# Layer-0 expert phase: scratch buffers merged into one tensor, expert indices loaded in groups, waits rearranged between the Vector, Tensor, Scalar and Sync engines

A Trainium2 kernel in raw Bass, reviewed for correctness before it was run.

## The reference

~~~python
import numpy as np
import jax
import jax.numpy as jnp
def _softmax(x, axis=-1):
    return jax.nn.softmax(x, axis=axis)
def _gelu(x):
    return jax.nn.gelu(x, approximate=True)
def _silu(x):
    return jax.nn.silu(x)
def _sigmoid(x):
    return jax.nn.sigmoid(x)
def _layernorm(x, axis=-1, eps=1e-05):
    m = jnp.mean(x, axis=axis, keepdims=True)
    v = jnp.var(x, axis=axis, keepdims=True)
    return (x - m) / jnp.sqrt(v + eps)
def _scatter_add(tgt, idx, src, axis=0):
    return tgt.at[idx].add(src)
def _segment_sum(src, seg, n):
    return jax.ops.segment_sum(src, seg, n)
kernel_name = 'mk_recurrent_d2_jaxref_r8_3ac51d'
def setup_inputs(seed: int=0):
    np.random.seed(seed)
    _w = jnp.asarray
    def _L0_attn_setup():
        import jax, jax.numpy as jnp
        import numpy as np
        import math
        DK = 128
        key = jax.random.key(seed)
        k1, k2 = jax.random.split(key)
        x = jax.random.normal(k1, (4, 256, 128), dtype=jnp.float32)
        W = jax.random.normal(k2, (128, 3 * DK), dtype=jnp.float32) * (1.0 / math.sqrt(128))
        b = jnp.zeros((3 * DK,), dtype=jnp.float32)
        return {'x': x, 'W': W, 'b': b}
    _L0_attn_in = _L0_attn_setup()
    def _L0_ffn_setup():
        import jax, jax.numpy as jnp
        import numpy as np
        from jax.scipy.linalg import expm
        D = 128
        E = 6
        K = 2
        H = 2 * D
        A4 = 4 * D
        NROT = 4
        LN_EPS = 1e-05
        def _xavier(key, shape):
            fan_in, fan_out = (shape[-2], shape[-1])
            lim = np.sqrt(6.0 / (fan_in + fan_out))
            return jax.random.uniform(key, shape, jnp.float32, -lim, lim)
        def _layernorm(x, g, b):
            mu = jnp.mean(x, axis=-1, keepdims=True)
            var = jnp.var(x, axis=-1, keepdims=True)
            return (x - mu) * jax.lax.rsqrt(var + LN_EPS) * g + b
        def _moe(xn, gate_w, gate_b, ew1, eb1, ew2, eb2):
            logits = xn @ gate_w + gate_b
            tw, ti = jax.lax.top_k(logits, K)
            tw = jax.nn.softmax(tw, axis=-1)
            w_full = jnp.sum(tw[..., None] * jax.nn.one_hot(ti, E, dtype=tw.dtype), axis=-2)
            h = jax.nn.gelu(jnp.einsum('bsd,edh->besh', xn, ew1) + eb1[None, :, None, :], approximate=False)
            eo = jnp.einsum('besh,ehd->besd', h, ew2) + eb2[None, :, None, :]
            return jnp.einsum('bse,besd->bsd', w_full, eo)
        def _rotate(x, gens):
            for i in range(NROT):
                x = x @ expm(gens[i])
            return x
        key = jax.random.key(seed)
        ks = jax.random.split(key, 16)
        x = jax.random.normal(ks[0], (4, 256, D), jnp.float32)
        gens_raw = _xavier(ks[1], (NROT, D, D))
        gens = 0.5 * (gens_raw - jnp.swapaxes(gens_raw, -1, -2))
        return {'x': x, 'ln_g': jnp.ones((D,), jnp.float32), 'ln_b': jnp.zeros((D,), jnp.float32), 'aw1': _xavier(ks[2], (D, A4)), 'ab1': jnp.zeros((A4,), jnp.float32), 'aw2': _xavier(ks[3], (A4, D)), 'ab2': jnp.zeros((D,), jnp.float32), 'gate_w': _xavier(ks[4], (D, E)), 'gate_b': jnp.zeros((E,), jnp.float32), 'ew1': _xavier(ks[5], (E, D, H)), 'eb1': jnp.zeros((E, H), jnp.float32), 'ew2': _xavier(ks[6], (E, H, D)), 'eb2': jnp.zeros((E, D), jnp.float32), 'gens': gens, 'gc_w': _xavier(ks[7], (2 * D, 1)), 'gc_b': jnp.zeros((1,), jnp.float32)}
    _L0_ffn_in = _L0_ffn_setup()
    def _L1_attn_setup():
        import jax, jax.numpy as jnp
        import numpy as np
        HEADS = 8
        K_SIZE = 64
        key = jax.random.key(seed)
        k1, k2, k3, k4 = jax.random.split(key, 4)
        B, C, D = (4, 256, 128)
        return {'x': jax.random.normal(k1, (B, C, D), dtype=jnp.float32), 'Mq': jax.random.normal(k2, (D, HEADS * K_SIZE), dtype=jnp.float32) * 0.02, 'Mk': jax.random.normal(k3, (D, HEADS * K_SIZE), dtype=jnp.float32) * 0.02, 'Mv': jax.random.normal(k4, (D, 128), dtype=jnp.float32) * 0.02}
    _L1_attn_in = _L1_attn_setup()
    def _L1_ffn_setup():
        import jax, jax.numpy as jnp
        import numpy as np
        B, T, D, H, E = (4, 256, 128, 512, 8)
        key = jax.random.key(seed)
        ks = jax.random.split(key, 7)
        x = jax.random.normal(ks[0], (B, T, D), dtype=jnp.float32)
        Wg = jax.random.normal(ks[1], (D, E), dtype=jnp.float32) / np.sqrt(D)
        bg = jax.random.normal(ks[2], (E,), dtype=jnp.float32) * 0.01
        W1 = jax.random.normal(ks[3], (E, D, H), dtype=jnp.float32) / np.sqrt(D)
        b1 = jax.random.normal(ks[4], (E, H), dtype=jnp.float32) * 0.01
        W2 = jax.random.normal(ks[5], (E, H, D), dtype=jnp.float32) / np.sqrt(H)
        b2 = jax.random.normal(ks[6], (E, D), dtype=jnp.float32) * 0.01
        return {'x': x, 'Wg': Wg, 'bg': bg, 'W1': W1, 'b1': b1, 'W2': W2, 'b2': b2}
    _L1_ffn_in = _L1_ffn_setup()
    _d = {'L0_attn_x': _L0_attn_in['x'], 'L0_attn_W': _L0_attn_in['W'], 'L0_attn_b': _L0_attn_in['b'], 'L0_ffn_ln_g': _L0_ffn_in['ln_g'], 'L0_ffn_ln_b': _L0_ffn_in['ln_b'], 'L0_ffn_aw1': _L0_ffn_in['aw1'], 'L0_ffn_ab1': _L0_ffn_in['ab1'], 'L0_ffn_aw2': _L0_ffn_in['aw2'], 'L0_ffn_ab2': _L0_ffn_in['ab2'], 'L0_ffn_gate_w': _L0_ffn_in['gate_w'], 'L0_ffn_gate_b': _L0_ffn_in['gate_b'], 'L0_ffn_ew1': _L0_ffn_in['ew1'], 'L0_ffn_eb1': _L0_ffn_in['eb1'], 'L0_ffn_ew2': _L0_ffn_in['ew2'], 'L0_ffn_eb2': _L0_ffn_in['eb2'], 'L0_ffn_gens': _L0_ffn_in['gens'], 'L0_ffn_gc_w': _L0_ffn_in['gc_w'], 'L0_ffn_gc_b': _L0_ffn_in['gc_b'], 'L1_attn_Mq': _L1_attn_in['Mq'], 'L1_attn_Mk': _L1_attn_in['Mk'], 'L1_attn_Mv': _L1_attn_in['Mv'], 'L1_ffn_Wg': _L1_ffn_in['Wg'], 'L1_ffn_bg': _L1_ffn_in['bg'], 'L1_ffn_W1': _L1_ffn_in['W1'], 'L1_ffn_b1': _L1_ffn_in['b1'], 'L1_ffn_W2': _L1_ffn_in['W2'], 'L1_ffn_b2': _L1_ffn_in['b2']}
    _x0 = _d['L0_attn_x']
    _d['L0_attn_x'] = jax.random.normal(jax.random.fold_in(jax.random.key(seed), 1), (8, 512, 128), dtype=_x0.dtype)
    del _x0
    return _d
def reference(L0_attn_x, L0_attn_W, L0_attn_b, L0_ffn_ln_g, L0_ffn_ln_b, L0_ffn_aw1, L0_ffn_ab1, L0_ffn_aw2, L0_ffn_ab2, L0_ffn_gate_w, L0_ffn_gate_b, L0_ffn_ew1, L0_ffn_eb1, L0_ffn_ew2, L0_ffn_eb2, L0_ffn_gens, L0_ffn_gc_w, L0_ffn_gc_b, L1_attn_Mq, L1_attn_Mk, L1_attn_Mv, L1_ffn_Wg, L1_ffn_bg, L1_ffn_W1, L1_ffn_b1, L1_ffn_W2, L1_ffn_b2):
    def _L0_attn_ref(x, W, b):
        import jax, jax.numpy as jnp
        import numpy as np
        import math
        DK = 128
        qkv = jnp.einsum('btc,cd->btd', x, W) + b
        q, k, v = jnp.split(qkv, 3, axis=-1)
        scale = 1.0 / math.sqrt(DK)
        weights = jnp.einsum('btc,bTc->btT', q, k) * scale
        T = weights.shape[-1]
        mask = jnp.tril(jnp.ones((T, T), dtype=jnp.float32))
        logits = jnp.where(mask == 0, jnp.float32(-9000000000000000.0), weights)
        attention = jax.nn.softmax(logits, axis=-1)
        values = jnp.einsum('btT,bTc->btc', attention, v)
        return values
    def _L0_ffn_ref(x, ln_g, ln_b, aw1, ab1, aw2, ab2, gate_w, gate_b, ew1, eb1, ew2, eb2, gens, gc_w, gc_b):
        import jax, jax.numpy as jnp
        import numpy as np
        from jax.scipy.linalg import expm
        D = 128
        E = 6
        K = 2
        H = 2 * D
        A4 = 4 * D
        NROT = 4
        LN_EPS = 1e-05
        def _xavier(key, shape):
            fan_in, fan_out = (shape[-2], shape[-1])
            lim = np.sqrt(6.0 / (fan_in + fan_out))
            return jax.random.uniform(key, shape, jnp.float32, -lim, lim)
        def _layernorm(x, g, b):
            mu = jnp.mean(x, axis=-1, keepdims=True)
            var = jnp.var(x, axis=-1, keepdims=True)
            return (x - mu) * jax.lax.rsqrt(var + LN_EPS) * g + b
        def _moe(xn, gate_w, gate_b, ew1, eb1, ew2, eb2):
            logits = xn @ gate_w + gate_b
            tw, ti = jax.lax.top_k(logits, K)
            tw = jax.nn.softmax(tw, axis=-1)
            w_full = jnp.sum(tw[..., None] * jax.nn.one_hot(ti, E, dtype=tw.dtype), axis=-2)
            h = jax.nn.gelu(jnp.einsum('bsd,edh->besh', xn, ew1) + eb1[None, :, None, :], approximate=False)
            eo = jnp.einsum('besh,ehd->besd', h, ew2) + eb2[None, :, None, :]
            return jnp.einsum('bse,besd->bsd', w_full, eo)
        def _rotate(x, gens):
            for i in range(NROT):
                x = x @ expm(gens[i])
            return x
        residual = x
        xn = _layernorm(x, ln_g, ln_b)
        abel = jax.nn.gelu(xn @ aw1 + ab1, approximate=False) @ aw2 + ab2
        nonabel = _rotate(_moe(xn, gate_w, gate_b, ew1, eb1, ew2, eb2), gens)
        combined = jnp.concatenate([abel, nonabel], axis=-1)
        gate = jax.nn.sigmoid(combined @ gc_w + gc_b)
        mixed = abel * (1.0 - gate) + nonabel * gate
        return residual + mixed
    def _L1_attn_ref(x, Mq, Mk, Mv):
        import jax, jax.numpy as jnp
        import numpy as np
        HEADS = 8
        K_SIZE = 64
        B, C, _ = x.shape
        H, K = (HEADS, K_SIZE)
        V = Mv.shape[1] // H
        q = (x @ Mq).reshape(B, H, C, K)
        k = (x @ Mk).reshape(B, H, C, K)
        v = (x @ Mv).reshape(B, H, C, V)
        scores = jnp.einsum('bhqk,bhck->bhqc', q, k).reshape(B * H, C, C)
        att = jax.nn.softmax(scores / jnp.sqrt(jnp.float32(K)), axis=1)
        att4 = att.reshape(B, C, H, C)
        out = jnp.einsum('bqhc,bhcd->bqhd', att4, v)
        return out.reshape(B, C, H * V)
    def _L1_ffn_ref(x, Wg, bg, W1, b1, W2, b2):
        import jax, jax.numpy as jnp
        import numpy as np
        B, T, D, H, E = (4, 256, 128, 512, 8)
        gate_scores = x @ Wg + bg
        top1 = jnp.argmax(gate_scores, axis=-1)
        onehot = jax.nn.one_hot(top1, Wg.shape[-1], dtype=x.dtype)
        h = jax.nn.relu(jnp.einsum('btd,edh->beth', x, W1) + b1[None, :, None, :])
        y = jnp.einsum('beth,ehd->betd', h, W2) + b2[None, :, None, :]
        out = jnp.einsum('betd,bte->btd', y, onehot)
        return out
    x = L0_attn_x
    xn = _layernorm(x, axis=-1)
    s = _L0_attn_ref(xn, L0_attn_W, L0_attn_b)
    g = _silu(_L0_ffn_ref(xn, L0_ffn_ln_g, L0_ffn_ln_b, L0_ffn_aw1, L0_ffn_ab1, L0_ffn_aw2, L0_ffn_ab2, L0_ffn_gate_w, L0_ffn_gate_b, L0_ffn_ew1, L0_ffn_eb1, L0_ffn_ew2, L0_ffn_eb2, L0_ffn_gens, L0_ffn_gc_w, L0_ffn_gc_b))
    x = x + s * g
    xn = _layernorm(x, axis=-1)
    s = _L1_attn_ref(xn, L1_attn_Mq, L1_attn_Mk, L1_attn_Mv)
    g = _silu(_L1_ffn_ref(xn, L1_ffn_Wg, L1_ffn_bg, L1_ffn_W1, L1_ffn_b1, L1_ffn_W2, L1_ffn_b2))
    x = x + s * g
    return x
_drawn_inputs = setup_inputs
def setup_inputs(seed=0):
    import zlib
    import numpy as np
    out = dict(_drawn_inputs(seed))
    spreads = {'L0_attn_b': (0.0, 0.1),
     'L0_ffn_ln_g': (1.0, 0.6),
     'L0_ffn_ln_b': (0.0, 0.8),
     'L0_ffn_ab1': (0.0, 0.8),
     'L0_ffn_ab2': (0.0, 0.8),
     'L0_ffn_gate_b': (0.0, 0.8),
     'L0_ffn_eb1': (0.0, 0.8),
     'L0_ffn_eb2': (0.0, 0.8)}
    factors = {'L0_ffn_gc_w': 3.356,
     'L1_attn_Mq': 8.0,
     'L1_attn_Mk': 8.0,
     'L1_attn_Mv': 8.0,
     'L1_ffn_Wg': 8.0,
     'L1_ffn_bg': 8.0,
     'L1_ffn_W1': 8.0,
     'L1_ffn_b1': 44.624,
     'L1_ffn_W2': 8.0,
     'L1_ffn_b2': 200.0}
    for name, (base, spread) in spreads.items():
        noise = np.random.default_rng([zlib.crc32(name.encode()), seed]).standard_normal(out[name].shape)
        drawn = base * np.exp(spread * noise) if base else spread * noise
        out[name] = jnp.asarray(drawn.astype(out[name].dtype))
    for name, factor in factors.items():
        out[name] = (out[name] * factor).astype(out[name].dtype)
    return out
~~~

## The kernel before

This version passed the check below.

Parts that the change does not touch are left out, as marked.

~~~python
import itertools
from contextlib import ExitStack
import concourse.bass as bass
from concourse import mybir
F32 = mybir.dt.float32
F32R = mybir.dt.float32r
ALU = mybir.AluOpType
ACT = mybir.ActivationFunctionType
AX = mybir.AxisListType
P = 128
EPS = 1e-5
BIG = 3.0e38
TAYLOR = 12
SQUARE = 4
def recurrent_d2_kernel(nc, x, W, b, ln_g, ln_b, aw1, ab1, aw2, ab2, gate_w, gate_b, ew1, eb1, ew2, eb2,
                        gens, gc_w, gc_b, Mq, Mk, Mv, Wg, bg, W1, b1, W2, b2, out):
    B, T, D = x.shape
    TT = T // P
    NT = B * TT
    AC = aw1.shape[1] // P
    E0, H0 = ew1.shape[0], ew1.shape[2]
    EC = H0 // P
    E1, H1 = W1.shape[0], W1.shape[2]
    HC = H1 // P
    G = gens.shape[0]
    HEADS = 8
    KS = Mq.shape[1] // HEADS
    HT = T // HEADS
    VD = D // HEADS
    SC0 = float(D) ** -0.5
    SC1 = float(KS) ** -0.5
    NB = NT + E1 - 1
    NTH = NT // 2
    NBH = 2 * NTH + E0 - 1
    NB0 = 2 * NBH
    DX = D + 1
# ... lines 37 to 39 left out
    ROWS = ROW_B1 + E1 * HC
    with ExitStack() as ctx:
        def sb(name, shape, dt=F32):
            return ctx.enter_context(nc.sbuf_tensor(name, shape, dt))
        early = ctx.enter_context(ExitStack())
        def sbe(name, shape, dt=F32):
            return early.enter_context(nc.sbuf_tensor(name, shape, dt))
        def sem(name):
            return ctx.enter_context(nc.semaphore(name))
# ... lines 49 to 67 left out
        x_half, y_half = ([nc.dram_tensor(f"{n}_half{h}", [NBH * P, w], F32).ap() for h in range(2)]
                          for n, w in (("x", D), ("y", DX)))
        x_sorted = nc.dram_tensor("x_sorted", [NB * P, D], F32).ap()
        y_sorted = nc.dram_tensor("y_sorted", [NB * P, D], F32).ap()
# ... lines 72 to 106 left out
        NXG = 4
# ... lines 108 to 117 left out
        banks = ctx.enter_context(nc.psum_tensor("bank", [P, 8, T], F32))
# ... lines 119 to 134 left out
        N_LD, N_LATE = 16 * 9, 16 * 7
# ... lines 136 to 193 left out
        N_CST = 6 + E1
# ... lines 195 to 227 left out
        def sbf(name, shape, dt=F32):
            return first.enter_context(nc.sbuf_tensor(name, shape, dt))
# ... lines 230 to 236 left out
        VBANK = (7, 3)
# ... lines 238 to 328 left out
        ROUNDS = 2
        assert ROUNDS * (B - 2) == TAYLOR
        TURNED, SQUARED = TAYLOR, TAYLOR + 1
        e_done = lambda r: r + 1 if r <= SQUARED else SQUARED + 1 + 2 * (r - SQUARED)
        LAST = SQUARED + SQUARE + G - 1
        def phase1(eng, batch):
            for bt in range(B - 2):
                batch(bt, bt % 2, True, {1: [bt * ROUNDS], 8: [bt * ROUNDS + 1]})
# ... lines 337 to 342 left out
        def _(pe):
# ... lines 344 to 387 left out
            def turn_weights(q):
# ... lines 389 to 399 left out
                mm.then_inc(wt_mm, 1)
            def gate(bt, at):
                pe.wait_ge(a_x2T, bt + 2)
                pe.wait_ge(ld_gt, 32)
# ... lines 404 to 414 left out
            def batch(bt, par, more, rounds):
# ... lines 416 to 492 left out
                after(9)
                if not more:
                    turn_weights(3)
                values(3)
# ... lines 497 to 516 left out
        def _(act):
# ... lines 518 to 536 left out
            def batch(bt, par, more, rounds):
# ... lines 538 to 543 left out
                for t in range(TT):
# ... lines 545 to 547 left out
                    act.activation(pr[t % 2][:, 0:(t + 1) * P], psum[4 + t % 2][:, 0:(t + 1) * P], ACT.Exp,
                                   bias=nm0[:, t % 2:t % 2 + 1], scale=1.0,
                                   accum_out=z0[:, t % 2:t % 2 + 1]).then_inc(a_p, 1)
                    if t == 1 and more:
                        store_xT(bt + 1, 1 - par)
                    if t == 2:
# ... lines 554 to 564 left out
        def _(dve):
# ... lines 566 to 571 left out
            dve.sem_inc(a_os, 2)
            groups = lambda a: a.rearrange("p (g d) -> p g d", g=G)
            def norm(bt, par):
                dve.wait_ge(r1_ok, bt + 1)
# ... lines 576 to 580 left out
            def store_round(r, bank):
                dve.wait_ge(e_mm, r + 2)
                if not isinstance(r, int) or r < TURNED:
                    dve.scalar_tensor_tensor(gE[:, :, :], groups(psum[bank][:, :]), coef[:, bass.ds(r, 1)],
                                             ident[:, :].unsqueeze(1).broadcast_to([P, G, D]),
# ... lines 586 to 594 left out
            def step(ins):
                ins.then_inc(a_c, 1)
                n_c[0] += 1
                dve.wait_ge(a_c, n_c[0])
            def store_gate(bt, at):
                dve.wait_ge(a_lgm, max(bt + 1, 2))
                dve.wait_ge(ld_gt, 32)
                dve.tensor_tensor(lg_all[:, bt * TT:(bt + 1) * TT, :],
                                  psum[2][:, at:at + TT * E0].rearrange("p (t e) -> p t e", t=TT),
                                  gate_row[:, :].unsqueeze(1).broadcast_to([P, TT, E0]), ALU.add).then_inc(a_lg, 1)
            over_e = lambda a: a.unsqueeze(2).broadcast_to([P, NTH, E0])
            over_t = lambda a: a.unsqueeze(2).broadcast_to([P, E0, NTH])
            flat0 = lambda a: a[:, :, :].rearrange("p e t -> p (e t)")
            def best(scores, m, oh):
                step(dve.tensor_reduce(m[:, :], scores, AX.X, ALU.max))
                step(dve.tensor_tensor(tie[:, :, :], scores, over_e(m[:, :]), ALU.is_equal))
                step(dve.tensor_tensor(tie[:, :, :], tie[:, :, :], rev[:, 0:1, 0:E0].broadcast_to([P, NTH, E0]), ALU.mult))
                step(dve.tensor_reduce(mt[:, :], tie[:, :, :], AX.X, ALU.max))
                step(dve.tensor_tensor(oh, tie[:, :, :], over_e(mt[:, :]), ALU.is_equal))
            def picks(h):
# ... lines 615 to 638 left out
            def slots(h):
# ... lines 640 to 648 left out
                last.then_inc(a_sl, 1)
                step(dve.tensor_tensor(leb0[:, :, :], end0[:, :].unsqueeze(1).broadcast_to([P, NBH, E0]),
                                       blk_no[:, 0:NBH].unsqueeze(2).broadcast_to([P, NBH, E0]), ALU.is_le))
                step(dve.tensor_reduce(exf0[:, :], leb0[:, :, :], AX.X, ALU.add))
                step(dve.tensor_scalar(exf0[:, :], exf0[:, :], float(E0 - 1), None, ALU.min))
                dve.tensor_copy(ex0[:, h * NBH:(h + 1) * NBH], exf0[:, :]).then_inc(a_ex, 1)
            def weight_sums():
                dve.wait_ge(ld_w, N_LD)
# ... lines 657 to 684 left out
            def batch(bt, par, more, rounds):
                def after(i):
                    for r in rounds.get(i, []):
                        store_round(r, 0 if i == 1 else 1)
                if more:
                    norm(bt + 1, 1 - par)
                if bt + 2 < B:
                    dve.wait_ge(ld_x[bt + 2], 16)
                    statistics(dve, bt + 2, par, lambda t: x_all[:, (bt + 2) * TT + t, :])
                after(1)
                dve.wait_ge(a_qkv, bt * 3 + 3)
                dve.tensor_tensor(va[par][:, :, :], psum[2][:, :].rearrange("p (t d) -> p t d", t=TT),
                                  bv_bc[:, :].unsqueeze(1).broadcast_to([P, TT, D]), ALU.add).then_inc(a_v, 1)
                def top(t):
# ... lines 699 to 703 left out
                    dve.wait_ge(a_p, bt * TT + t + 1)
                    dve.tensor_reduce(nm0[:, t % 2:t % 2 + 1], s[:, 0:(t + 1) * P], AX.X, ALU.max,
                                      negate=True).then_inc(a_mx, 1)
                def store_turned(t):
# ... lines 708 to 724 left out
                after(5)
                if not more:
                    store_weights(0)
                top(3)
                if routes:
                    first_blocks(h)
                after(7)
                if not more:
                    store_weights(1)
                store_turned(2)
                after(8)
                if not more:
                    store_weights(2)
                store_turned(3)
# ... lines 739 to 745 left out
                if bt == 1:
                    weight_sums()
                if not more:
                    store_weights(3)
            for bt in range(B - 2):
                batch(bt, bt % 2, True, {1: [bt * ROUNDS], 8: [bt * ROUNDS + 1]})
            last_two(batch)
            dve.wait_ge(r_ev, G - 1)
            dve.tensor_tensor(scr[:, 0, :], rot, gc_bc[:, 1, :], ALU.mult).then_inc(r_ev, 1)
            dve.wait_ge(r_ev, G)
            dve.tensor_reduce(rotx[:, D:DX], scr[:, 0, :], AX.X, ALU.add).then_inc(r_ev, 1)
            for q in (0, 2):
                dve.wait_ge(r_mm, 1 + q)
                dve.tensor_copy(w_e2[:, 3 * q:3 * q + 3, :],
                                psum[4 + q][:, 0:3 * DX].rearrange("p (i d) -> p i d", i=3)).then_inc(w_ok, 1)
            for q in range(2):
                dve.wait_ge(r_mm, 5 + q)
                dve.tensor_tensor(b2x[:, 3 * q:3 * q + 3, :],
                                  psum[2 - q][:, 0:3 * DX].rearrange("p (i d) -> p i d", i=3),
                                  ab2_bc[:, :].unsqueeze(1).broadcast_to([P, 3, DX]), ALU.subtract).then_inc(w_ok, 1)
        first.close()
        NY, NW, LEAD = 4, 3, 3
        NU = 3
        CT = B * AC
        MBANK = (5, 6)
        ABANKS = ((4, 7), (5, 6))
        xgT0 = [sbe(f"xgT0{i}", [P, P]) for i in range(2)]
        wst0 = [sbe(f"wst0{i}", [P, H0]) for i in range(NW)]
        hT0 = [sbe(f"hT0{i}", [P, H0]) for i in range(NW)]
        ys0 = [sbe(f"ys0{i}", [P, DX]) for i in range(NY)]
        yg_first = sbe("yg_first", [P, 2 * NTH * DX])
        yg_half = [a.rearrange("p (t w d) -> p t w d", t=NTH, w=2) for a in (yg_first[:, :], pool_xy[:, :])]
        hid = [sbe(f"hid{i}", [P, T]) for i in range(NU)]
        rr = [sbe(f"rr{i}", [P, TT, D]) for i in range(2)]
        tanh_r = sbe("tanh_r", [P, TT, D])
        gz, gz2, gt, og, gw1, gw2 = (sbe(n, [P, TT]) for n in ("gz", "gz2", "gt", "og", "gw1", "gw2"))
        sc3, tie3 = (sbe(n, [P, TT, E1]) for n in ("sc3", "tie3"))
        mm3, mt3, ve3, r3 = (sbe(n, [P, TT]) for n in ("mm3", "mt3", "ve3", "r3"))
        bn3 = sbe("bn3", [P, TT, 6])
        mv3 = sbe("mv3", [P, TT, 2])
        mq_ok = sem("mq_ok")
        o_ld = [sem(f"o_ld{i}") for i in range(NXG)]
        o_T = sem("o_T")
        o_Ts = sem("o_Ts")
        o_w = sem("o_w")
        o_up = sem("o_up")
        o_h = sem("o_h")
        o_dn = sem("o_dn")
        o_y = sem("o_y")
        o_st = [sem(f"o_st{i}") for i in range(NY)]
        f_th = sem("f_th")
        f_w = sem("f_w")
        f_xa = sem("f_xa")
# ... lines 799 to 803 left out
        f_gz = sem("f_gz")
        f_gt = sem("f_gt")
        f_og = sem("f_og")
        f_u = sem("f_u")
        f_r0 = sem("f_r0")
        f_r = sem("f_r")
        f_tr = sem("f_tr")
        f_q = sem("f_q")
        f_x1 = sem("f_x1")
        f_v3 = sem("f_v3")
        f_r3 = sem("f_r3")
        f_xs3 = sem("f_xs3")
        f_T3 = sem("f_T3")
        f_Ts3 = sem("f_Ts3")
        f_lg3 = sem("f_lg3")
        f_s3 = sem("f_s3")
        f_oh3 = sem("f_oh3")
        in_half = lambda h, t: yg_half[h][:, t % NTH, :, :]
        @blk.gpsimd
        def _(pool):
            pool.wait_ge(ld_late, N_LATE)
            pool.tensor_scalar(mq[:, :], mq[:, :], SC1, None, ALU.mult).then_inc(mq_ok, 1)
            pool.wait_ge(ld_w, N_LD)
            for bt in range(B):
                part = xn_all[:, bt * TT:(bt + 1) * TT, :]
                pool.tensor_tensor(part, part, ab2_bc[:, 0:D].unsqueeze(1).broadcast_to([P, TT, D]), ALU.add)\
                    .then_inc(f_xa, 1)
            def gather(g):
                h = g // NTH
                for w, slot_w in enumerate((slot1, slot2)):
                    pool.indirect_dma_start(
                        out=yg_half[h][:, g % NTH, w, :], out_offset=None, in_=y_half[h],
                        in_offset=bass.IndirectOffsetOnAxis(ap=slot_w[:, g:g + 1], axis=0)).then_inc(f_yg[g // TT], 16)
            def stored(blocks):
                for j in range(NY):
                    pool.wait_ge(o_st[j], 16 * ((blocks - 1 - j) // NY + 1))
            stored(NBH)
            for g in range(NTH):
                gather(g)
            pool.wait_ge(t_sc0[1], 16 * 2 * NTH)
            stored(NB0)
            def residual(bt):
                pool.wait_ge(f_u, bt + 1)
                pool.wait_ge(f_xa, bt + 1)
                pool.tensor_tensor(rr[bt % 2][:, :, :], rr[bt % 2][:, :, :], xn_all[:, bt * TT:(bt + 1) * TT, :], ALU.add)\
                    .then_inc(f_r0, 1)
            def new_x(bt):
                pool.wait_ge(f_q, bt + 1)
                xb = x_all[:, bt * TT:(bt + 1) * TT, :]
                pool.tensor_tensor(xb, xb, rr[bt % 2][:, :, :], ALU.add).then_inc(f_x1, 1)
            def power(bt):
                pool.wait_ge(f_v3, bt + 1)
                pool.tensor_tensor(r3[:, :], ve3[:, :], half_neg[:, 0:TT], ALU.pow).then_inc(f_r3, 1)
            for bt in range(B + 2):
                if 2 <= bt:
                    new_x(bt - 2)
                if 1 <= bt <= B:
                    residual(bt - 1)
                if 2 <= bt:
                    power(bt - 2)
                if bt < 6:
                    for g in range(NTH + (0, 4, 7, 10, 12, 14)[bt], NTH + (4, 7, 10, 12, 14, 16)[bt]):
                        gather(g)
        @blk.tensor
        def _(pe):
            pe.wait_ge(a_os, B * TT + 2)
            pe.wait_ge(a_ex, 2)
            def turn_rows(k):
                pe.wait_ge(o_ld[k % NXG], 16 * (k // NXG + 1))
                if k:
                    pe.wait_ge(o_Ts, k)
                pe.transpose(psum[3][:, 0:P], xg0[k % NXG][:, :], ident[:, :]).then_inc(o_T, 1)
            def expert_up(k):
                pe.wait_ge(o_Ts, k + 1)
                pe.wait_ge(o_w, k + 1)
                if k == 1:
                    pe.wait_ge(w_ok, 6)
                if k > 1:
                    pe.wait_ge(o_h, k - 1)
                for c in range(EC):
                    mm = pe.matmul(psum[k % 2][:, c * P:(c + 1) * P], wst0[k % NW][:, c * P:(c + 1) * P], xgT0[k % 2][:, :],
                                   start=True, stop=True)
                mm.then_inc(o_up, 1)
            def expert_down(k):
                e = pe.value_load(ex0[0:1, k:k + 1], min_val=0, max_val=E0 - 1)
                pe.wait_ge(o_h, k + 1)
                if k > 1:
                    pe.wait_ge(o_y, k - 1)
                for c in range(EC):
                    mm = pe.matmul(psum[MBANK[k % 2]][:, 0:DX], hT0[k % NW][:, c * P:(c + 1) * P],
                                   w_e2[:, bass.ds(e * EC + c, 1), :].rearrange("p a d -> p (a d)"),
                                   start=(c == 0), stop=(c == EC - 1))
                mm.then_inc(o_dn, 1)
            for i in range(NB0 + LEAD):
                if i < NB0:
                    turn_rows(i)
                if 0 <= i - 1 < NB0:
                    expert_up(i - 1)
                if i >= LEAD:
                    expert_down(i - LEAD)
            def up(c):
                bt, n = c // AC, c % AC
                if c == 0:
                    pe.wait_ge(o_h, NB0)
                if c >= NU:
                    pe.wait_ge(f_h, c - NU + 1)
                pe.matmul(psum[c % NU][:, :], w_u1[:, n * P:(n + 1) * P], xn2T[:, bt * T:(bt + 1) * T],
                          start=True, stop=True).then_inc(f_up, 1)
            def down(c):
                bt, n = c // AC, c % AC
                a, b_ = (psum[i] for i in ABANKS[bt % 2])
                pe.wait_ge(f_h, c + 1)
                if n == 0 and bt == 1:
                    pe.wait_ge(o_y, NB0)
                if n == 0 and bt > 1:
                    pe.wait_ge(f_u, bt - 1)
                    pe.wait_ge(f_gz, bt - 1)
                for t in range(TT):
                    dst = a[:, t * DX:(t + 1) * DX] if t < 3 else b_[:, 0:DX]
                    mm = pe.matmul(dst, hid[c % NU][:, t * P:(t + 1) * P], w_a2[:, n, :],
                                   start=(n == 0 and t in (0, 3)), stop=(n == AC - 1), skip_group_check=True)
                mm.then_inc(f_dn, 1)
            def next_T(bt):
                pe.wait_ge(f_xs3, bt + 1)
                pe.wait_ge(f_s3, bt) if bt else pe.wait_ge(o_Ts, NB0)
                for t in range(TT):
                    mm = pe.transpose(psum[3][:, t * P:(t + 1) * P], xn_all[:, bt * TT + t, :], ident[:, :])
# ... lines 931 to 939 left out
            up(0)
            up(1)
            for c in range(CT):
                bt, n = c // AC, c % AC
                if c + 2 < CT:
                    up(c + 2)
                if n == 0 and bt > 2:
                    next_T(bt - 3)
                down(c)
                if n == 1 and bt > 2:
                    next_scores(bt - 3)
            for bt in range(B - 3, B):
                next_T(bt)
                next_scores(bt)
        @blk.scalar
        def _(act):
            act.wait_ge(a_dmr, 2)
            act.activation(th[:, :], dm[:, :], ACT.Tanh, scale=0.5).then_inc(f_th, 1)
            act.wait_ge(a_ex, 2)
            for k in range(NB0):
                e = act.value_load(ex0[0:1, k:k + 1], min_val=0, max_val=E0 - 1)
                act.wait_ge(o_up, k + 1)
                if k >= NW:
                    act.wait_ge(o_dn, k - NW + 1)
                for c in range(EC):
                    ins = act.activation(hT0[k % NW][:, c * P:(c + 1) * P], psum[k % 2][:, c * P:(c + 1) * P], ACT.Gelu,
                                         bias=cols[:, bass.ds(e * EC + (ROW_EB1 + c), 1)], scale=1.0)
                ins.then_inc(o_h, 1)
            def gelu(c):
                act.wait_ge(f_up, c + 1)
                if c >= NU:
                    act.wait_ge(f_dn, c - NU + 1)
                act.activation(hid[c % NU][:, :], psum[c % NU][:, :], ACT.Gelu, bias=col(ROW_AB1 + c % AC), scale=1.0)\
                    .then_inc(f_h, 1)
            def gate_tanh(bt):
                act.wait_ge(f_gz, bt + 1)
                act.wait_ge(aux_ok, 3)
                act.activation(gt[:, :], gz[:, :], ACT.Tanh, bias=gcb_half[:, 0:1], scale=0.5).then_inc(f_gt, 1)
            def first_part(bt):
# ... lines 979 to 982 left out
                for t in range(TT):
                    src = a[:, t * DX:t * DX + D] if t < 3 else b_[:, 0:D]
                    ins = act.activation(rr[bt % 2][:, t, :], src, ACT.Copy, scale=og[:, t:t + 1])
                ins.then_inc(f_u, 1)
            def silu_tanh(bt):
                act.wait_ge(f_r, bt + 1)
                if bt:
                    act.wait_ge(f_q, bt)
                act.activation(tanh_r[:, :, :], rr[bt % 2][:, :, :], ACT.Tanh, scale=0.5).then_inc(f_tr, 1)
            def next_store(bt):
                act.wait_ge(f_T3, bt + 1)
# ... lines 994 to 1003 left out
                gelu(bt * AC + 3)
                if bt:
                    silu_tanh(bt - 1)
                if bt + 1 < B:
                    gelu(bt * AC + 4)
            gate_tanh(B - 1)
            first_part(B - 1)
            next_store(B - 3)
            silu_tanh(B - 1)
            next_store(B - 2)
            next_store(B - 1)
        @blk.vector
        def _(dve):
            n_c = [0]
            def step(ins):
                ins.then_inc(f_c, 1)
                n_c[0] += 1
                dve.wait_ge(f_c, n_c[0])
            dve.wait_ge(a_ex, 2)
            dve.wait_ge(ld_w, N_LD)
            dve.wait_ge(w_ok, 6)
            def copy_weight(k):
                e = dve.value_load(ex0[0:1, k:k + 1], min_val=0, max_val=E0 - 1)
                if k >= NW:
                    dve.wait_ge(o_up, k - NW + 1)
                dve.tensor_copy(wst0[k % NW][:, :], w_e1[:, bass.ds(e, 1), :].rearrange("p a h -> p (a h)")).then_inc(o_w, 1)
            def store_turned(k):
                dve.wait_ge(o_T, k + 1)
                if k > 1:
                    dve.wait_ge(o_up, k - 1)
                dve.tensor_scalar(xgT0[k % 2][:, :], psum[3][:, 0:P], col(ROW_G), col(ROW_LB), ALU.mult, ALU.add)\
                   .then_inc(o_Ts, 1)
            def finish_block(k):
                e = dve.value_load(ex0[0:1, k:k + 1], min_val=0, max_val=E0 - 1)
                dve.wait_ge(o_dn, k + 1)
                if k >= NY:
                    dve.wait_ge(o_st[k % NY], 16 * (k // NY))
                dve.tensor_tensor(ys0[k % NY][:, :], psum[MBANK[k % 2]][:, 0:DX],
                                  b2x[:, bass.ds(e, 1), :].rearrange("p a d -> p (a d)"), ALU.add).then_inc(o_y, 1)
            copy_weight(0)
            for i in range(NB0 + LEAD):
                if i < NB0:
                    store_turned(i)
                if i + 1 < NB0:
                    copy_weight(i + 1)
                if i >= LEAD:
                    finish_block(i - LEAD)
            dve.wait_ge(f_th, 1)
            dve.tensor_scalar(w2t[:, :], th[:, :], 0.5, 0.5, ALU.mult, ALU.add)
            step(dve.tensor_scalar(w1t[:, :], th[:, :], -0.5, 0.5, ALU.mult, ALU.add))
            def gate_sums(bt):
                tiles = slice(bt * TT, (bt + 1) * TT)
                half = yg_half[bt * TT // NTH][:, bt * TT % NTH:bt * TT % NTH + TT, :, D]
                a, b_ = (psum[i] for i in ABANKS[bt % 2])
                dve.wait_ge(f_yg[bt], 16 * 2 * TT)
                dve.tensor_tensor(gz[:, :], half[:, :, 0], w1t[:, tiles], ALU.mult)
                step(dve.tensor_tensor(gz2[:, :], half[:, :, 1], w2t[:, tiles], ALU.mult))
                step(dve.tensor_tensor(gz[:, :], gz[:, :], gz2[:, :], ALU.add))
                dve.wait_ge(f_dn, (bt + 1) * AC)
                dve.tensor_tensor(gz[:, 0:3], gz[:, 0:3], a[:, 0:3 * DX].rearrange("p (t d) -> p t d", t=3)[:, :, D], ALU.add)
# ... lines 1064 to 1073 left out
            def mix(bt):
                r = rr[bt % 2]
                dve.wait_ge(f_r0, bt + 1)
                for t in range(TT):
# ... lines 1078 to 1084 left out
            def finish(bt):
                r = rr[bt % 2]
                dve.wait_ge(f_tr, bt + 1)
                step(dve.scalar_tensor_tensor(r[:, :, :], tanh_r[:, :, :], 1.0, r[:, :, :], ALU.add, ALU.mult))
                dve.scalar_tensor_tensor(r[:, :, :], r[:, :, :], 0.5, s_all[:, bt * TT:(bt + 1) * TT, :],
                                         ALU.mult, ALU.mult).then_inc(f_q, 1)
# ... lines 1091 to 1105 left out
            def next_route(bt):
                d3 = lambda a: a.unsqueeze(2).broadcast_to([P, TT, E1])
                dve.wait_ge(f_lg3, bt + 1)
                dve.tensor_tensor(sc3[:, :, :], psum[3][:, 0:TT * E1].rearrange("p (t e) -> p t e", t=TT),
                                  bg_row[:, :].unsqueeze(1).broadcast_to([P, TT, E1]), ALU.add).then_inc(f_s3, 1)
                dve.wait_ge(f_s3, bt + 1)
                step(dve.tensor_reduce(mm3[:, :], sc3[:, :, :], AX.X, ALU.max))
                step(dve.tensor_tensor(tie3[:, :, :], sc3[:, :, :], d3(mm3[:, :]), ALU.is_equal))
                step(dve.tensor_tensor(tie3[:, :, :], tie3[:, :, :], rev[:, :, :], ALU.mult))
                step(dve.tensor_reduce(mt3[:, :], tie3[:, :, :], AX.X, ALU.max))
                dve.tensor_tensor(oh_all[:, bt * TT:(bt + 1) * TT, :], tie3[:, :, :], d3(mt3[:, :]), ALU.is_equal)\
                   .then_inc(f_oh3, 1)
# ... lines 1118 to 1121 left out
                    finish(bt - 2)
                if bt <= B:
                    gate_scales(bt - 1)
                if 2 <= bt <= B + 1:
                    next_stats(bt - 2)
                if 3 <= bt:
                    next_route(bt - 3)
                if 2 <= bt <= B + 1:
                    next_norm(bt - 2)
                if bt <= B:
                    mix(bt - 1)
        @blk.sync
        def _(sp):
            def load(k):
                if k in (0, NBH):
                    sp.wait_ge(t_sc0[k // NBH], 16 * 2 * NTH)
                if k >= NXG:
                    sp.wait_ge(o_T, k - NXG + 1)
                sp.dma_start(xg0[k % NXG][:, :], x_half[k // NBH][k % NBH * P:(k % NBH + 1) * P, :]).then_inc(o_ld[k % NXG], 16)
            def store(k):
                sp.wait_ge(o_y, k + 1)
                sp.dma_start(y_half[k // NBH][k % NBH * P:(k % NBH + 1) * P, :], ys0[k % NY][:, :]).then_inc(o_st[k % NY], 16)
            sp.wait_ge(a_ex, 1)
            for k in range(NXG - 1):
                load(k)
            for i in range(NB0 + LEAD):
                if i + NXG - 1 < NB0:
                    load(i + NXG - 1)
                if i >= LEAD:
                    store(i - LEAD)
        early.close()
        b2_bc = sb("b2_bc", [P, E1, D])
        cnt = sb("cnt", [P, E1])
        nblk, end, beg = (sb(n, [P, E1]) for n in ("nblk", "end", "beg"))
        slot_f = sb("slot_f", [P, NT])
        slot = sb("slot", [P, NT], mybir.dt.uint32)
        ex_f = sb("ex_f", [P, NB])
        ex = sb("ex", [P, NB], mybir.dt.int32)
        ld_b = sem("ld_b")
        t_rs = sem("t_rs")
        t_mm = sem("t_mm")
# ... lines 1163 to 1166 left out
        ST = HEADS * TT
        SH = ST // 2
        HH = HEADS // 2
        TH = T // 2
        IT = HH * TT
        GEN = IT // 2
        LAG = 4
        SLOTS = 6
        PB = 2 * SLOTS
# ... lines 1176 to 1178 left out
        pb = [sb(f"pb{i}", [P, T]) for i in range(PB)]
        view = lambda i, a, n: pb[i][:, a * n * E1:(a + 1) * n * E1]
        run, off = (view(PB - 1, a, NT).rearrange("p (e t) -> p e t", e=E1) for a in range(2))
        gtk, reset = (view(PB - 2, a, NT).rearrange("p (e t) -> p e t", e=E1) for a in range(2))
# ... lines 1183 to 1185 left out
        s1 = sb("s1", [P, NT, D])
        part = lambda a, n: xn_all[:, a:a + n, :]
        row = lambda a, n=1: part(a, n).rearrange("p a d -> p (a d)")
        xg, xgT, ys = ([row(a), row(a + 1)] for a in (0, 2, 4))
        wst, hT = ([row(a, HC), row(a + HC, HC)] for a in (6, 6 + 2 * HC))
        yg, th3, ob = (part(i * TT, TT) for i in range(3))
        slot_b = sb("slot_b", [P, TT], mybir.dt.uint32)
        n_s = sem("n_s")
        n_mx = sem("n_mx")
# ... lines 1195 to 1217 left out
        PROJ, VAL, TURN = range(3)
        MIXED = {1: (PROJ, 0), 3: (PROJ, 1), 4: (PROJ, 2), 5: (TURN, 0), 7: (PROJ, 3), 8: (PROJ, 4), 9: (VAL, 0),
                 11: (PROJ, 5), 12: (PROJ, 6), 13: (PROJ, 7), 15: (TURN, 1)}
        FIRST_USES = 1 + HEADS
        uses = itertools.count(FIRST_USES)
        use_no = {(bt, i): next(uses) for bt in range(B) for i, (what, num) in MIXED.items()
                  if not (what == TURN and num == 0 and bt == 0) and not (what != TURN and bt == B - 1)}
        LAST_USE = next(uses)
        mixed_bank = lambda u: psum[4 + u % 2] if u < FIRST_USES else psum[6]
        values_in = lambda bt: 1 if bt == 0 else use_no[bt - 1, 9] + 1
        pairs_in = lambda bt: FIRST_USES if bt == 0 else use_no[bt - 1, 13] + 1
        turn_use = lambda g: LAST_USE if g == 2 * B - 1 else use_no[(g // 2, 15) if g % 2 == 0 else (g // 2 + 1, 5)]
        score_banks = lambda k: 2 * (k % 3)
        PLAIN, SUMS = range(2)
        BEFORE = 4
        GATHER_AT = (3, SH + 3)
        SUM_AT = (5, GEN + 5)
        LOAD = -2
        XT, UP, DN = range(3)
        up_part = lambda par, c: psum[((0, 1), (2, 4))[c // 2][par]][:, c % 2 * P:(c % 2 + 1) * P]
        def blocks(eng, make):
            def step(i, par):
                for d in (LOAD, XT, UP, DN):
                    if not isinstance(i, int) or 0 <= i - d < NB:
                        make(d, i - d, (par - d) % 2)
            make(LOAD, 0, 0)
            make(LOAD, 1, 1)
            for i in range(4):
                step(i, i % 2)
            with eng.Fori(2, NB // 2 - 1) as half:
                for par in range(2):
                    step(half * 2 + par, par)
            for i in range(NB // 2 * 2 - 2, NB + DN):
                step(i, i % 2)
        def layer1(eng, body, make=None, enter=None, leave=None):
            for bt in range(BEFORE):
                body(bt, PLAIN, False)
            if make:
                eng.wait_ge(t_ex, 1)
                if enter:
                    enter()
                blocks(eng, make)
                if leave:
                    leave()
# ... lines 1262 to 1264 left out
        def _(pool):
# ... lines 1266 to 1282 left out
            def body(bt, kind, last):
                for n in range(ST):
                    if isinstance(bt, int) and bt < BEFORE:
                        if bt == 0 and n == 0:
                            pool.wait_ge(t_slot, 1)
                        now = bt * ST + n
                        for g in range(min(now * 3 // 8, NT), min((now + 1) * 3 // 8, NT)):
                            pool.indirect_dma_start(
                                out=x_sorted, out_offset=bass.IndirectOffsetOnAxis(ap=slot[:, g:g + 1], axis=0),
                                in_=xn_all[:, g, :], in_offset=None).then_inc(t_sc, 16)
                    if kind == SUMS and n in (2, ST // 2 + 2):
                        pool.wait_ge(g_sl, (bt - 4) * 2 + n // (ST // 2) + 1)
                    if n % 2 == 0:
# ... lines 1296 to 1301 left out
                        pool.tensor_tensor(vs[s][:, :, :],
# ... lines 1303 to 1305 left out
                                           ALU.mult).then_inc(n_vs, 1)
                    if kind == SUMS and n in (0, ST // 2):
                        k = (bt - 4) * 2 + n // (ST // 2)
                        if n == 0:
# ... lines 1310 to 1313 left out
                    t = n % SH - GATHER_AT[0]
                    if kind == SUMS and 0 <= t < TT:
                        pool.indirect_dma_start(
                            out=yg[:, t, :], out_offset=None, in_=y_sorted,
                            in_offset=bass.IndirectOffsetOnAxis(ap=slot_b[:, t:t + 1], axis=0)).then_inc(g_y, 16)
                    if kind == SUMS and 0 <= n % SH - 2 * SUM_AT[0] - 1 < 3 and not (last and n > SH):
                        sum_up((bt - 4) * 2 + n // SH, n % SH - 2 * SUM_AT[0] - 1)
            def make(stage, k, par):
                if stage == XT:
                    e = pool.value_load(ex[0:1, bass.ds(k, 1)], min_val=0, max_val=E1 - 1)
                    pool.wait_ge(m_up, k + 1)
                    pool.tensor_copy(wst[par][:, :], w_1[:, bass.ds(e, 1), :].rearrange("p a h -> p (a h)"))\
# ... lines 1326 to 1332 left out
        def _(pe):
# ... lines 1334 to 1345 left out
            def v_part(bank, bt):
                for j in range(TT):
                    at = bt * T + j * P
                    mm = pe.matmul(bank[:, j * P:(j + 1) * P], xn2T[:, at:at + P], mv[:, :], start=True, stop=True)
                mm.then_inc(mb_full, 1)
            def turn_heads(bank, g):
# ... lines 1352 to 1355 left out
            def value(k):
# ... lines 1357 to 1361 left out
                for ab in range(2):
                    at = (ab * 2 + i // TT % 2) * P
                    for c in range(TT):
                        mm = pe.matmul(bank[c * 2 * VD:(c + 1) * 2 * VD, at:at + P],
                                       vs[k % SLOTS][:, ab, c * 2 * VD:(c + 1) * 2 * VD],
                                       pb[k % SLOTS * 2 + ab][:, c * P:(c + 1) * P],
                                       start=(i % GEN == 0 and ab == 0), stop=(i % TT == TT - 1), skip_group_check=True)
                mm.then_inc(n_av, 1)
            def score(k):
# ... lines 1371 to 1399 left out
            def body(bt, kind, last):
                for i in range(0, IT, 2):
# ... lines 1402 to 1408 left out
                    mixed(bt, i + 1)
            def expert(k):
                return pe.value_load(ex[0:1, bass.ds(k, 1)], min_val=0, max_val=E1 - 1)
            def make(stage, k, par):
                if stage == XT:
# ... lines 1414 to 1650 left out
_INS = ['L0_attn_x', 'L0_attn_W', 'L0_attn_b', 'L0_ffn_ln_g', 'L0_ffn_ln_b', 'L0_ffn_aw1', 'L0_ffn_ab1', 'L0_ffn_aw2',
# ... lines 1652 to 1654 left out
_OUTS = [((8, 512, 128), 'float32')]
def kernel(**inputs):
# ... lines 1657 to 1662 left out
    for name in _INS:
        a = _np.ascontiguousarray(inputs[name])
        arrays[f"in_{name}_dram"] = a
        args.append(nc.dram_tensor(f"in_{name}_dram", a.shape, _mybir.dt.from_np(a.dtype), kind="ExternalInput").ap())
    for i, (shape, dtype) in enumerate(_OUTS):
        dt = _mybir.dt.from_np(_np.dtype(dtype))
        args.append(nc.dram_tensor(f"out_{i}_dram", shape, dt, kind="ExternalOutput").ap())
# ... lines 1670 to 1674 left out
~~~

## The change

The change shortens the per-block overhead of the layer-0 expert loop. Expert numbers are read into registers eight at a time by `expert_reader`, and only once the half of `ex0` they come from is ready. Waits on the Vector engine that other waits already imply are dropped, and the output ring `ys0` grows from four to six slots, with its reuse guard moved to the Sync engine's `load`. To save SBUF, `rr` and `tanh_r` share the tensor `turns` with `xgT0`, `wst0` and `hT0`, which are dead by then.

~~~diff
--- before.py
+++ after.py
@@ -763,22 +763,24 @@
                 dve.tensor_tensor(b2x[:, 3 * q:3 * q + 3, :],
                                   psum[2 - q][:, 0:3 * DX].rearrange("p (i d) -> p i d", i=3),
                                   ab2_bc[:, :].unsqueeze(1).broadcast_to([P, 3, DX]), ALU.subtract).then_inc(w_ok, 1)
         first.close()
-        NY, NW, LEAD = 4, 3, 3
+        NY, NW, LEAD = 6, 3, 3
         NU = 3
         CT = B * AC
         MBANK = (5, 6)
         ABANKS = ((4, 7), (5, 6))
-        xgT0 = [sbe(f"xgT0{i}", [P, P]) for i in range(2)]
-        wst0 = [sbe(f"wst0{i}", [P, H0]) for i in range(NW)]
-        hT0 = [sbe(f"hT0{i}", [P, H0]) for i in range(NW)]
+        turns = sbe("turns", [P, 2 * P + 2 * NW * H0])
+        take = lambda at, n: turns[:, at:at + n]
+        xgT0 = [take(i * P, P) for i in range(2)]
+        wst0 = [take(2 * P + i * H0, H0) for i in range(NW)]
+        hT0 = [take(2 * P + (NW + i) * H0, H0) for i in range(NW)]
         ys0 = [sbe(f"ys0{i}", [P, DX]) for i in range(NY)]
         yg_first = sbe("yg_first", [P, 2 * NTH * DX])
         yg_half = [a.rearrange("p (t w d) -> p t w d", t=NTH, w=2) for a in (yg_first[:, :], pool_xy[:, :])]
         hid = [sbe(f"hid{i}", [P, T]) for i in range(NU)]
-        rr = [sbe(f"rr{i}", [P, TT, D]) for i in range(2)]
-        tanh_r = sbe("tanh_r", [P, TT, D])
+        rr = [take(i * T, T).rearrange("p (t d) -> p t d", t=TT) for i in range(2)]
+        tanh_r = take(2 * T, T).rearrange("p (t d) -> p t d", t=TT)
         gz, gz2, gt, og, gw1, gw2 = (sbe(n, [P, TT]) for n in ("gz", "gz2", "gt", "og", "gw1", "gw2"))
         sc3, tie3 = (sbe(n, [P, TT, E1]) for n in ("sc3", "tie3"))
         mm3, mt3, ve3, r3 = (sbe(n, [P, TT]) for n in ("mm3", "mt3", "ve3", "r3"))
         bn3 = sbe("bn3", [P, TT, 6])
@@ -818,8 +820,21 @@
         f_lg3 = sem("f_lg3")
         f_s3 = sem("f_s3")
         f_oh3 = sem("f_oh3")
         in_half = lambda h, t: yg_half[h][:, t % NTH, :, :]
+        GROUP = 8
+        def expert_reader(eng, which):
+            known = {}
+            def expert(k):
+                if k < NB0 and k not in known:
+                    eng.wait_ge(a_ex, k // NBH + 1)
+                    to = min(k + GROUP, (k // NBH + 1) * NBH)
+                    _, found = nc.values_load_multi_w_load_instructions(
+                        ex0[0:1, k:to], engines=[which], min_val=0, max_val=E0 - 1,
+                        skip_runtime_bounds_check_because="the table is clipped to the number of experts")
+                    known.update(zip(range(k, to), found))
+                return known.get(k)
+            return expert
         @blk.gpsimd
         def _(pool):
             pool.wait_ge(ld_late, N_LATE)
             pool.tensor_scalar(mq[:, :], mq[:, :], SC1, None, ALU.mult).then_inc(mq_ok, 1)
@@ -866,9 +881,9 @@
                         gather(g)
         @blk.tensor
         def _(pe):
             pe.wait_ge(a_os, B * TT + 2)
-            pe.wait_ge(a_ex, 2)
+            expert = expert_reader(pe, mybir.EngineType.PE)
             def turn_rows(k):
                 pe.wait_ge(o_ld[k % NXG], 16 * (k // NXG + 1))
                 if k:
                     pe.wait_ge(o_Ts, k)
@@ -884,9 +899,9 @@
                     mm = pe.matmul(psum[k % 2][:, c * P:(c + 1) * P], wst0[k % NW][:, c * P:(c + 1) * P], xgT0[k % 2][:, :],
                                    start=True, stop=True)
                 mm.then_inc(o_up, 1)
             def expert_down(k):
-                e = pe.value_load(ex0[0:1, k:k + 1], min_val=0, max_val=E0 - 1)
+                e = expert(k)
                 pe.wait_ge(o_h, k + 1)
                 if k > 1:
                     pe.wait_ge(o_y, k - 1)
                 for c in range(EC):
@@ -894,8 +909,9 @@
                                    w_e2[:, bass.ds(e * EC + c, 1), :].rearrange("p a d -> p (a d)"),
                                    start=(c == 0), stop=(c == EC - 1))
                 mm.then_inc(o_dn, 1)
             for i in range(NB0 + LEAD):
+                expert(max(i - LEAD + 1, 0))
                 if i < NB0:
                     turn_rows(i)
                 if 0 <= i - 1 < NB0:
                     expert_up(i - 1)
@@ -954,11 +970,11 @@
         @blk.scalar
         def _(act):
             act.wait_ge(a_dmr, 2)
             act.activation(th[:, :], dm[:, :], ACT.Tanh, scale=0.5).then_inc(f_th, 1)
-            act.wait_ge(a_ex, 2)
+            expert = expert_reader(act, mybir.EngineType.Activation)
             for k in range(NB0):
-                e = act.value_load(ex0[0:1, k:k + 1], min_val=0, max_val=E0 - 1)
+                e = expert(k)
                 act.wait_ge(o_up, k + 1)
                 if k >= NW:
                     act.wait_ge(o_dn, k - NW + 1)
                 for c in range(EC):
@@ -1018,31 +1034,30 @@
             def step(ins):
                 ins.then_inc(f_c, 1)
                 n_c[0] += 1
                 dve.wait_ge(f_c, n_c[0])
-            dve.wait_ge(a_ex, 2)
             dve.wait_ge(ld_w, N_LD)
             dve.wait_ge(w_ok, 6)
+            expert = expert_reader(dve, mybir.EngineType.DVE)
             def copy_weight(k):
-                e = dve.value_load(ex0[0:1, k:k + 1], min_val=0, max_val=E0 - 1)
-                if k >= NW:
+                e = expert(k)
+                if NW <= k <= LEAD + 1:
                     dve.wait_ge(o_up, k - NW + 1)
                 dve.tensor_copy(wst0[k % NW][:, :], w_e1[:, bass.ds(e, 1), :].rearrange("p a h -> p (a h)")).then_inc(o_w, 1)
             def store_turned(k):
                 dve.wait_ge(o_T, k + 1)
-                if k > 1:
+                if 1 < k <= LEAD:
                     dve.wait_ge(o_up, k - 1)
                 dve.tensor_scalar(xgT0[k % 2][:, :], psum[3][:, 0:P], col(ROW_G), col(ROW_LB), ALU.mult, ALU.add)\
                    .then_inc(o_Ts, 1)
             def finish_block(k):
-                e = dve.value_load(ex0[0:1, k:k + 1], min_val=0, max_val=E0 - 1)
+                e = expert(k)
                 dve.wait_ge(o_dn, k + 1)
-                if k >= NY:
-                    dve.wait_ge(o_st[k % NY], 16 * (k // NY))
                 dve.tensor_tensor(ys0[k % NY][:, :], psum[MBANK[k % 2]][:, 0:DX],
                                   b2x[:, bass.ds(e, 1), :].rearrange("p a d -> p (a d)"), ALU.add).then_inc(o_y, 1)
             copy_weight(0)
             for i in range(NB0 + LEAD):
+                expert(i + 2)
                 if i < NB0:
                     store_turned(i)
                 if i + 1 < NB0:
                     copy_weight(i + 1)
@@ -1136,13 +1151,14 @@
                 if k in (0, NBH):
                     sp.wait_ge(t_sc0[k // NBH], 16 * 2 * NTH)
                 if k >= NXG:
                     sp.wait_ge(o_T, k - NXG + 1)
+                if k >= NY + LEAD:
+                    sp.wait_ge(o_st[(k - LEAD) % NY], 16 * ((k - LEAD) // NY))
                 sp.dma_start(xg0[k % NXG][:, :], x_half[k // NBH][k % NBH * P:(k % NBH + 1) * P, :]).then_inc(o_ld[k % NXG], 16)
             def store(k):
                 sp.wait_ge(o_y, k + 1)
                 sp.dma_start(y_half[k // NBH][k % NBH * P:(k % NBH + 1) * P, :], ys0[k % NY][:, :]).then_inc(o_st[k % NY], 16)
-            sp.wait_ge(a_ex, 1)
             for k in range(NXG - 1):
                 load(k)
             for i in range(NB0 + LEAD):
                 if i + NXG - 1 < NB0:
~~~

## The check

The check is the build for the chip, then a run in the instruction-level simulator with its race detector on. The run must end, and the outputs must be finite and agree with the reference within bounds. The ways it can end:

A. it passes
B. a data race: two accesses to the same memory (SBUF, PSUM or DRAM) that nothing orders, a PSUM bank conflict among them
C. a semaphore race: a wait that different increments can meet, or an increment or clear that is not ordered with a wait and can change what the wait sees
D. deadlock or hang: instructions wait on each other for ever, whether the build finds the cycle, the simulator stops, or the run times out
E. NaN or inf turns up in an output or on the way
F. wrong values: finite, but they differ from the reference by more than the check allows
G. a read of memory that was never written or still holds another tile's data, or an access out of bounds
H. the build refuses the kernel: no space, an operand or instruction that the hardware rules do not allow, or a check of the builder such as low-precision accumulation
I. the chip stops the program with an error

## The review, before the run

The sizes are TT=4, NTH=16, NBH=37, NB0=74, LEAD=3, NW=3 and NY=6.

**Output ring `ys0` (least trusted).** The Vector engine writes it in `finish_block(m)`, and the DMA of `store(m)` reads it. Slot reuse needs `store(m-6)` complete before `finish_block(m)`. The old guard, `dve.wait_ge(o_st[k % NY], ...)`, ran for every block with k >= NY.

The new guard sits in `load(k)`: `sp.wait_ge(o_st[(k - LEAD) % NY], 16 * ((k - LEAD) // NY))`. With k = m+3 this waits for `store(m-6)`. The chain to the writer is `o_ld` to `turn_rows(m+3)`, then `o_T` to `store_turned(m+3)`, which precedes `finish_block(m)` in Vector program order. The chain holds for m = 6 to 70.

Loads stop at k = 73, since SP calls `load(i + NXG - 1)` only `if i + NXG - 1 < NB0`. Blocks m = 71, 72 and 73 would need loads 74, 75 and 76, which do not exist.
- `finish_block(71)` rewrites `ys0[5]`, read by `store(65)`.
- `finish_block(72)` rewrites `ys0[0]`, read by `store(66)`.
- `finish_block(73)` rewrites `ys0[1]`, read by `store(67)`.

The last guard executed, in `load(73)`, covers `store(64)`. The remaining waits in these iterations are `o_dn` on the Vector engine, and `o_Ts`, `o_w`, `o_h` and `o_y` on the Tensor engine. `o_y` says that the Vector engine wrote a block, not that the DMA read it. Pool's `stored(NB0)` waits for those stores but orders nothing on the Vector engine before these writes.

Queue order does not help for `store(67)`. The Trainium skill's page "DMA: Bandwidth & Descriptors" says completion is not FIFO per issuing engine and that the semaphore's full count is the ordering available. Even if FIFO were granted, `store(67)` is issued after `load(73)`, so no later load could vouch for it. `store(67)` against `finish_block(73)` is an unordered DMA-read against Vector-write pair.

**`o_st` counts.** `stored(37)` asks for 7 stores in slot 0 and 6 in each other slot. `stored(74)` asks for 13, 13, 12, 12, 12, 12. Both match NY=6. Up to m = 70 each store is issued after its slot's previous one was awaited, so intermediate waits are exact. Later only the final total is awaited, which needs every increment.

**`wst0` without its wait for k >= 5.** The preceding `finish_block(k-5)` waited for `expert_down(k-5)`. The Tensor engine issues that in iteration k-2, after `expert_up(k-3)`, the slot's last reader. The Trainium skill's page "TensorE: Matmul & The Clock Gate" says matmuls complete in program order. Safe.

**`xgT0` without its wait for k >= 4.** `finish_block(k-4)` waited for `expert_down(k-4)`, which follows `expert_up(k-2)`. Safe.

**`turns` aliasing.** It holds 1792 floats: `xgT0` 0–256, `wst0` 256–1024, `hT0` 1024–1792. `rr` covers 0–1024 and `tanh_r` 1024–1536. `first_part` follows gate work that waits for `f_dn`, and `up(0)` waits for `o_h` at NB0, so every read of `xgT0` and `wst0` is finished. The Vector engine waited for `o_dn` at 74 before the chain to `tanh_r`, so `hT0` is free. Safe.

**`ex0` and `a_ex`.** Groups stop at the half boundary (32–36, then 37–44), and each load waits for `k // NBH + 1`. Both increments come from earlier Vector code, so there is no hang. Each preload precedes its use: `expert(i + 2)` on Vector, `expert(max(i - LEAD + 1, 0))` on Tensor. Past NB0 the helper returns `None`, and that is never used as an index.

**Removed `a_ex` waits.** `load(0)` still waits for the scatter through `t_sc0[0]`. The Tensor engine keeps `a_os`, and reaches `expert_up` only through `o_Ts`, which follows the Vector engine's `w_ok` wait. The placement of `xg0` is not shown, so a small doubt remains.

**SP deadlock.** `load(k)` runs in iteration k-3 and waits for `store(k-9)`, issued in iteration k-6. No cycle.

**Space, shapes and numerics.** The scratch shrinks by 1536 floats and `ys0` adds 258. The views are plain column slices, and no arithmetic changes. Holding grouped indices raises register pressure, a small build risk.

Chances: A 8%, B 81%, C 3%, D 2%, E 0.5%, F 1.5%, G 1%, H 2.5%, I 0.5%.

Forecast: B

## The result

The version failed with a data race.

~~~text
RaceCondition: Single-core race (core 0)
WRITE(ys01) without proper synchronization with prior op READ(ys01) that updates o_st1 to 192, but this WRITE only waited on o_st1 >= 176. The prior op is SDMA packets on HWDGE queue of SP (qSPDynamicHW) engines 0,1,2,3,4,5,6,7,8,9,10,11,12,13,14,15 (#170 on engine 0).
Prior Instruction I-9134 :  SP DMACopy wait:S[o_y]>=68 out=[dt.float32@y_half1_set+495360:[[129, 128], [1, 129]]] in=[dt.float32@ys01_set:[[129, 128], [1, 129]]] queue=qSPDynamicHW mode=Copy oob_is_err=True cce_op=AluOpType.bypass single_packet=False ant_dge_precooked=True  update:S[o_st1]+=16
Current Instruction I-8296 : DVE TensorTensor out=[dt.float32@ys01_set:[[129, 128], [1, 129]]] in=[dt.float32@bank_set+3072:[[4096, 128], [1, 129]], dt.float32@b2x_set:R[DVE_tmp_8301][[774, 128], [1, 129]]] op=AluOpType.add  update:S[o_y]++1
~~~

## The repair

A later version passed the same check. Against the failing version:

~~~diff
--- before.py
+++ after.py
@@ -1046,18 +1046,20 @@
             def store_turned(k):
                 dve.wait_ge(o_T, k + 1)
                 if 1 < k <= LEAD:
                     dve.wait_ge(o_up, k - 1)
                 dve.tensor_scalar(xgT0[k % 2][:, :], psum[3][:, 0:P], col(ROW_G), col(ROW_LB), ALU.mult, ALU.add)\
                    .then_inc(o_Ts, 1)
             def finish_block(k):
                 e = expert(k)
                 dve.wait_ge(o_dn, k + 1)
+                if k >= NB0 - LEAD:
+                    dve.wait_ge(o_st[k % NY], 16 * (k // NY))
                 dve.tensor_tensor(ys0[k % NY][:, :], psum[MBANK[k % 2]][:, 0:DX],
                                   b2x[:, bass.ds(e, 1), :].rearrange("p a d -> p (a d)"), ALU.add).then_inc(o_y, 1)
             copy_weight(0)
             for i in range(NB0 + LEAD):
                 expert(i + 2)
                 if i < NB0:
                     store_turned(i)
                 if i + 1 < NB0:
                     copy_weight(i + 1)
~~~

## Why

**The fault.** Each slot of the `ys0` ring is written by the Vector engine in `finish_block(m)` and read by the DMA of `store(m)`. With `NY` = 6, `finish_block(m)` may write only after `store(m - 6)` has completed. The change removed the Vector engine's wait for this and put a wait into `load` on the Sync engine:

`sp.wait_ge(o_st[(k - LEAD) % NY], 16 * ((k - LEAD) // NY))`

That wait reaches the Vector engine only by a chain. `load(k)` raises `o_ld`, `turn_rows(k)` waits for it and raises `o_T`, and `store_turned(k)` waits for that, ahead of `finish_block(k - 3)`. So block m is guarded by that wait only if `load(m + 3)` exists.

With `NB0` = 74 the last load is 73, because of `if i + NXG - 1 < NB0:`. It guards block 70. Blocks 71, 72 and 73 have no such guard, and nothing else orders block 73's write. That wait misses the last `LEAD` blocks, whether `NY` is 4 or 6.

**The message.**
- Slot 1 holds blocks 1, 7, …, 67, 73. Block 67 is its twelfth, so its store brings `o_st1` to 12 × 16 = 192.
- The prior DMA waits for `o_y` >= 68, which is `store(67)`. Its offset into `y_half1` is 495360 = 30 × 128 × 129, and 67 - 37 = 30.
- The write reads `bank` at 3072 = 6 × 512, so bank 6, which `MBANK` gives to odd blocks. The write to slot 1 after block 67 is `finish_block(73)`.
- The 176 it had waited for comes from `load(70)`: (70 - 3) % 6 = 1 and 16 × (67 // 6) = 176. That covers `store(61)`. Only `load(76)` would ask for 192, and it does not exist.

**The repair.** The two lines in `finish_block` remove the fault:

`if k >= NB0 - LEAD:`
`dve.wait_ge(o_st[k % NY], 16 * (k // NY))`

The condition selects blocks 71, 72 and 73, exactly the ones that the wait in `load` does not reach. The waits are:
- block 71: `o_st5` >= 176, reached by `store(65)`;
- block 72: `o_st0` >= 192, reached by `store(66)`;
- block 73: `o_st1` >= 192, reached by `store(67)`.

Each value is the full count up to and including the store that last read the slot, so the write now follows the read. This is a cure and not a way to quiet the check. It cannot hang on those stores: each itself waits for `o_y` of a block finished earlier on the Vector engine, and the loads that Sync issues before it wait for nothing from blocks 71 to 73.

**Lines with no part in it.** The merged `turns` tensor, `expert_reader` and its group loads, the dropped `o_up` waits and the removed `a_ex` waits are all unchanged in the version that passed. So is the wait in `load`, which is sound for blocks 6 to 70.

**Not settled.** By the code, the wait in `load` does not reach blocks 71 and 72 either, but the message names only block 73. The message does not say why the checker reported that one; Sync issues `store(65)` and `store(66)` before `load(73)` but `store(67)` after it, which may matter to the checker. No run shows whether the values would have come out wrong.

## On a chip

The fault is real on a chip: nothing would keep the Vector engine from overwriting a slot that `store` is still reading, and rows of an earlier block in `y_half` could then hold a later block's values, and nothing in the kernel would report it. This rests on the code and on the Trainium skill's "DMA: Bandwidth & Descriptors", which gives the full completion count as the ordering a kernel has. How often the timing would expose it is not run.

## The review in hindsight

The review forecast the race and its place. The deciding step was to write the new guard as a chain from `load(m+3)` to `finish_block(m)` and then ask where the chain ends: "Blocks m = 71, 72 and 73 would need loads 74, 75 and 76, which do not exist."

It then named the pair of the message: "`finish_block(73)` rewrites `ys0[1]`, read by `store(67)`." It also closed off the other orderings, by noting that `o_y` reports the Vector engine's write and not the DMA's read, and that Pool's `stored(NB0)` does not hold back the Vector engine.

The places it called safe, such as `turns`, `wst0`, `xgT0` and the group loads, stayed as they were in the version that passed.

## What to carry to other kernels

When a buffer-reuse wait moves from the writer to another engine's earlier step, list which trips of the writer that step still precedes. A guard that rides on a prefetch stops when the prefetch stops, so the last trips, as many as the guarding step's number runs ahead of the writer's, must be checked for an ordering of their own. Work out the semaphore value each of those last writes needs and compare it with the highest value any wait that reaches it has asked for. A semaphore raised by the writer says nothing by itself about whether the DMA that reads what it wrote has finished.
